# A change to a kernel

A Trainium2 kernel in Tile for eight cores. Each change is traced through the code before it is run; then its result is given, and at the end why.

## The inputs

From the reference program:

~~~python
kernel_name = 'mk_seq_preln_d1_jaxref_r8_70b0e6'
~~~

The reference program's inputs, by name, type and shape, before any split over the cores:

~~~text
L0_attn_x: bfloat16 [1, 1024, 256]
L0_attn_Wq: bfloat16 [256, 256]
L0_attn_bq: bfloat16 [256]
L0_attn_Wk: bfloat16 [256, 256]
L0_attn_bk: bfloat16 [256]
L0_attn_Wv: bfloat16 [256, 256]
L0_attn_bv: bfloat16 [256]
L0_attn_Wo: bfloat16 [256, 256]
L0_attn_bo: bfloat16 [256]
L0_ffn_gate_w: bfloat16 [256, 768]
L0_ffn_up_w: bfloat16 [256, 768]
L0_ffn_down_w: bfloat16 [768, 256]
L0_ffn_gate_scale: bfloat16 [768]
L0_ffn_up_scale: bfloat16 [768]
L0_ffn_down_scale: bfloat16 [256]
~~~

## The kernel

This version passes the check below.

~~~python
import numpy as np
import ml_dtypes
from contextlib import ExitStack
import concourse.bass as bass
from concourse import mybir
from concourse.libnrt import CoreAddress, get_dma_mask_from_physical, logical_to_physical_core_id
BF = mybir.dt.bfloat16
F32 = mybir.dt.float32
I16 = mybir.dt.int16
ALU = mybir.AluOpType
ACTF = mybir.ActivationFunctionType
NORM2_MAX = 240.0 ** 2
G8 = [list(range(8))]
ALL8 = ("core_a", "core_b", "hbm")
NH, E, FI = 16, 256, 768
def input_shard_spec():
    return {"L0_attn_x": (None, ALL8, None)}
def _const_tables():
    hm = np.zeros((128, 8, 128), np.float32)
    for p in range(128):
        hm[p, p // 16] = 1.0
    d = np.arange(128) % 16
    theta = np.power(10000.0, -(d // 2 * 2).astype(np.float64) / 16.0).astype(np.float32)
    sign = np.where(d % 2 == 0, -1.0, 1.0)
    slot = np.arange(128)
    per = []
    for r in range(8):
        mask = (slot[:, None] <= 8 * np.arange(16)[None, :] + r).astype(np.float64)
        ang = ((128 * r + slot)[None, :].astype(np.float32) * theta[:, None]).astype(np.float64)
        per.append(np.concatenate([np.cos(ang), np.sin(ang) * sign[:, None], mask], axis=1))
    b = lambda a: a.astype(ml_dtypes.bfloat16)
    cen = (np.eye(256) - 1.0 / 256).reshape(2, 128, 256).transpose(1, 0, 2).reshape(128, 512)
    shm = np.where(np.arange(1031)[None, :] - 7 <= 8 * slot[:, None], 0.0, -1e30)
    return b(shm), b(np.concatenate([hm.reshape(128, 1024), cen], axis=1)), b(np.concatenate(per, axis=0))
def kernel(tc, ins, outs):
    nc = tc.nc
    out = outs[0]
    shm_np, hm_np, tab_np = _const_tables()
    shm_d = nc.inline_tensor(shm_np, name="shifted_mask")
    hm_d = nc.inline_tensor(hm_np, name="head_tab")
    tab_d = nc.inline_tensor(tab_np, name="core_tab")
    V, S, P, G, SP = nc.vector, nc.scalar, nc.tensor, nc.gpsimd, nc.sync
    with ExitStack() as st:
        sb = st.enter_context(tc.sbuf_pool(name="sb", bufs=1))
        ps = st.enter_context(tc.psum_pool(name="ps", bufs=1))
        T = lambda shape, dt, name: sb.tile(shape, dt, name=name)
        B = lambda bank, shape, dt, name, off=0: ps.tile(shape, dt, name=name, offset=2048 * bank + off)
        st.enter_context(tc.manual_schedule())
        x_sb = T([128, E], BF, "x_sb"); xs = T([128, 2, E], BF, "xs"); xq_sb = T([128, 2, E], BF, "xq_sb"); bob = T([128, E], BF, "bob")
        tab = T([128, 272], BF, "tab"); ident = T([128, 128], BF, "ident"); hmc = T([128, 1536], BF, "hmc")
        hmx = hmc[:, 0:1024].rearrange("p (h q) -> p h q", h=8)
        cen = hmc[:, 1024:1536].rearrange("p (t e) -> p t e", t=2)
        wk = T([128, 2, E], BF, "wk"); wq = T([128, 2, E], BF, "wq")
        wv = T([128, 2, E], BF, "wv"); wo = T([128, 2, E], BF, "wo")
        brow = T([128, 3, E], BF, "brow"); brs = T([128, 2, E], BF, "brs"); scl = T([128, 384], BF, "scl"); uscol = T([128, 1], BF, "uscol"); usb = T([128, 1], F32, "usb")
        fw = T([128, 768], BF, "fw")
        wt = lambda n: ins[n][:, :].rearrange("(t p) e -> p t e", p=128)
        row = lambda n: ins[n][:].rearrange("(o f) -> o f", o=1)
        V.memset(brow[:], 0.0)
        SP.dma_start(out=x_sb[:], in_=ins["L0_attn_x"][0])
        SP.dma_start(out=bob[:], in_=row("L0_attn_bo").broadcast_to([128, E]))
        S.dma_start(out=wq[:], in_=wt("L0_attn_Wq"))
        S.dma_start(out=wk[:], in_=wt("L0_attn_Wk"))
        for i, b in enumerate(("bq", "bk", "bv")):
            G.dma_start(out=brow[0:1, i, :], in_=row("L0_attn_" + b))
        pid = SP.partition_id()
        S.dma_start(out=wv[:], in_=wt("L0_attn_Wv"))
        SP.dma_start(out=tab[:], in_=tab_d[bass.ds(pid * 128, 128), :])
        SP.dma_start(out=hmc[:], in_=hm_d[:, :])
        SP.dma_start(out=wo[:], in_=wt("L0_attn_Wo"))
        ti = SP.snap(pid * 3 // 4)
        SP.dma_start(out=fw[:, 0:256].rearrange("p (k c) -> p k c", k=2), in_=wt("L0_ffn_gate_w").rearrange("p k (t c) -> t p k c", t=6)[bass.ds(ti, 1)].rearrange("o p k c -> (o p) k c"))
        SP.dma_start(out=fw[:, 256:512].rearrange("p (k c) -> p k c", k=2), in_=wt("L0_ffn_up_w").rearrange("p k (t c) -> t p k c", t=6)[bass.ds(ti, 1)].rearrange("o p k c -> (o p) k c"))
        SP.dma_start(out=fw[:, 512:768], in_=ins["L0_ffn_down_w"][bass.ds(ti * 128, 128), :])
        SP.dma_start(out=scl[:, 0:128], in_=row("L0_ffn_gate_scale")[:, bass.ds(ti * 128, 128)].broadcast_to([128, 128]))
        SP.dma_start(out=uscol[:], in_=ins["L0_ffn_up_scale"][bass.ds(ti * 128, 128)].rearrange("(f o) -> f o", o=1))
        SP.dma_start(out=scl[:, 128:384], in_=row("L0_ffn_down_scale").broadcast_to([128, E]))
        mask = tab[:, 256:272]
        negm = T([128, 1024], BF, "negm")
        dz = T([128, 512], BF, "dz"); V.memset(dz[:], 0.0)
        mhalf = T([128, 1], F32, "mhalf"); V.memset(mhalf[:], -0.5)
        dum = T([128, 1], F32, "dum")
        S.activation(dum[:], mhalf[:], ACTF.Exp)
        onef = T([128, 128], BF, "onef"); V.memset(onef[:], 1.0)
        ones = onef[0:1, :]
        G.affine_select(out=ident[:], in_=onef[:], compare_op=ALU.is_equal, fill=0.0, base=0, pattern=[[-1, 128]], channel_multiplier=1)
        vp = T([128, NH, 17], BF, "vp")
        V.memset(vp[:, :, 16:17], 1.0)
        Pt = [T([128, 8, 128], BF, "P%d" % R) for R in range(8)]
        V.memset(Pt[4][:, :, 0:64], 0.0)
        V.memset(brs[:], 0.0)
        for R in (1, 2, 3):
            V.memset(Pt[R][:, :, 0:16 * R], 0.0)
        dmy = B(7, [128, 512], F32, "dmy")
        def spin(n, w=512, d=None):
            for _ in range(n):
                P.matmul((d or dmy)[:, 0:w], lhsT=dz[:, 0:128], rhs=dz[:, 0:w], start=True, stop=True)
        def ln_stats(src, nm):
            stt = T([128, 6], F32, nm + "s"); mv = T([128, 2], F32, nm + "mv")
            ve = T([128, 1], F32, nm + "ve"); rs = T([128, 1], F32, nm + "rs")
            V.bn_stats(stt[:], src)
            V.bn_aggr(mv[:], stt[:])
            V.tensor_scalar(ve[:], mv[:, 1:2], 1e-5, None, ALU.add)
            G.tensor_tensor(rs[:], ve[:], mhalf[:], ALU.pow)
            return mv, rs
        def ln_apply(dst, src, st_):
            V.tensor_scalar(dst, src, st_[0][:, 0:1], st_[1][:], ALU.subtract, ALU.mult)
        swp = lambda ap: ap.rearrange("p (i s) -> p i s", s=2)[:, :, ::-1]
        def w_transpose(p, w, t):
            for k in range(2):
                P.transpose(p[:, k, :], w[:, t, k * 128:(k + 1) * 128], ident[:])
        def bias_mm(p, bi, half):
            for s in range(2):
                P.matmul(p[:, s, :], lhsT=(brs if s else brow)[:, bi, half * 128:half * 128 + 128], rhs=onef[:], start=(s == 0), stop=False, skip_group_check=True)
        def proj(p, wT, half):
            for s in range(2):
                for k in range(2):
                    P.matmul(p[:, s, :], lhsT=wT[half][s][:, k, :], rhs=xnT[:, k, :], start=False, stop=(k == 1), skip_group_check=True)
        kg = [T([128, 8, 128], BF, "kg%d" % i) for i in range(2)]
        qg = [T([128, 128], BF, "qg%d" % i) for i in range(2)]
        vg = T([128, 8, NH * 17], BF, "vg")
        wgl = T([128, 8, 768], BF, "wgl")
        ng = T([128, 8, 32], BF, "ng")
        ccm = tc.collective(replica_groups=G8, shared_outs=[xq_sb[:], kg[0][0:64], kg[0][64:128], qg[0][:], qg[1][:], kg[1][:], vg[:], ng[:], wgl[:]], sems=8)
        cc = ccm.__enter__()
        sems = cc.sems
        arriving = {}
        def bcast(i, dst, src, **kw):
            inc, dsts = arriving.get(i, (0, []))
            arriving[i] = (inc + cc.remote_dma_broadcast_einops(dst, src, remote_sem=sems[i], **kw), dsts + [dst])
        def acquire(i):
            cc.wait_inc(sems[i], arriving[i][0], acquire=arriving[i][1])
        wTs = {n: [[T([128, 2, 128], BF, "%sT%d%d" % (n, t, s)) for s in range(2)] for t in range(2)] for n in ("wq", "wk")}
        def evac_half(n, t, p):
            S.copy(wTs[n][t][0][:], p[:])
            S.copy(wTs[n][t][1][:].rearrange("p k (i s) -> p k i s", s=2), p[:].rearrange("p k (i s) -> p k i s", s=2)[:, :, :, ::-1])
        spin(5)
        stk = ln_stats(x_sb[:], "lnk")
        xn = T([128, E], BF, "xn"); xnT = T([128, 2, 128], BF, "xnT")
        for R in (7, 6):
            G.memset(Pt[R][:, :, 0:16 * R], 0.0)
        ln_apply(xn[:], x_sb[:], stk)
        V.tensor_copy(brs[0:1].rearrange("p k (i s) -> p (k i) s", s=2), swp(brow[0:1, 0:2, :].rearrange("p k f -> p (k f)")))
        pwT = [B(i, [128, 2, 128], BF, "pw%d" % i) for i in range(4)]
        wl = (("wq", 0, wq), ("wk", 0, wk), ("wq", 1, wq), ("wk", 1, wk))
        def w_prep(i):
            n, t, w = wl[i]
            w_transpose(pwT[i], w, t)
            evac_half(n, t, pwT[i])
        w_prep(0)
        spin(1, 256)
        w_prep(1)
        w_prep(2)
        pq = [B(4, [128, 2, 128], F32, "pq0"), B(0, [128, 2, 128], F32, "pq1")]
        pk = [B(5, [128, 2, 128], F32, "pk0"), B(1, [128, 2, 128], F32, "pk1")]
        xp = B(6, [128, 2, 128], BF, "xp")
        for k in range(2):
            P.transpose(xp[:, k, :], xn[:, k * 128:(k + 1) * 128], ident[:])
        sxb = T([128, 1], F32, "sxb"); mxb = T([128, 1], F32, "mxb")
        V.scalar_tensor_tensor(xs[:, 0, :], x_sb[:], 1.0, bob[:], ALU.mult, ALU.add, accum_out=sxb[:])
        V.tensor_copy(xnT[:], xp[:])
        V.tensor_scalar(mxb[:], sxb[:], 1.0 / E, None, ALU.mult)
        V.tensor_scalar(xs[:, 1, :], xs[:, 0, :], mxb[:], None, ALU.subtract)
        bcast(0, xq_sb[:].rearrange("p t e -> p (t e)"), xs[:].rearrange("p t e -> p (t e)"), rearrange="R (c S) f -> S (R c) f", sizes={"c": 16, "S": 8})
        fe = T([128, 768], BF, "fe"); fq = T([128, 768], BF, "fq")
        w_prep(3)
        bias_mm(pq[0], 0, 0)
        bias_mm(pk[0], 1, 0)
        kT = [T([128, 128], BF, "kT%d" % i) for i in range(2)]
        qs = [T([128, 8, 16], BF, "qs%d" % i) for i in range(2)]
        t_ = {}
        def rmul(p, nm):
            t_[nm] = T([128, 2, 128], BF, "r" + nm)
            V.tensor_tensor(t_[nm][:], p[:], tab[:, 0:256].rearrange("p (s q) -> p s q", s=2), ALU.mult)
        def radd(dst, nm):
            r = (lambda ap: ap.rearrange("p (c s) -> p c s", s=8)) if nm[0] == "q" else (lambda ap: ap)
            V.tensor_tensor(dst, r(t_[nm][:, 0, :]), r(t_[nm][:, 1, :]), ALU.add)
        A2A = dict(rearrange="R p (S c) -> S p (R c)", sizes={"S": 8, "c": 16})
        qbd = [[T([128, 4, 128], BF, "qbd%d%d" % (i, g)) for g in range(2)] for i in range(2)]
        def expand(half):
            for hg in range(2):
                V.tensor_tensor(qbd[half][hg][:], qg[half][:].unsqueeze(1).broadcast_to([128, 4, 128]), hmx[:, 4 * hg:4 * hg + 4, :], ALU.mult)
        proj(pq[0], wTs["wq"], 0)
        rmul(pq[0], "q0")
        proj(pk[0], wTs["wk"], 0)
        rmul(pk[0], "k0")
        radd(qs[0][:].rearrange("p s c -> p c s"), "q0")
        radd(kT[0][:], "k0")
        bcast(1, qg[0][:], qs[0][:].rearrange("p s c -> p (s c)"), **A2A)
        for i, rows in enumerate((slice(0, 64), slice(64, 128))):
            bcast(2 + i, kg[0][rows], kT[0][rows, :], repeat="R p f -> S p R f")
        wvT = T([128, 2, E], BF, "wvT"); woT = T([128, 2, E], BF, "woT"); woc = T([128, 2, E], BF, "woc")
        pwv = B(6, [128, 2, 2, 128], BF, "pwv")
        for t in range(2):
            w_transpose(pwv[:, t], wv, t)
        S.copy(wvT[:].rearrange("p k (t f) -> p t k f", t=2), pwv[:])
        bias_mm(pq[1], 0, 1)
        bias_mm(pk[1], 1, 1)
        proj(pq[1], wTs["wq"], 1)
        rmul(pq[1], "q1")
        proj(pk[1], wTs["wk"], 1)
        rmul(pk[1], "k1")
        acquire(1)
        expand(0)
        pwo = B(2, [128, 2, 2, 128], BF, "pwo"); pwc = B(6, [128, 2, E], F32, "pwc")
        for t in range(2):
            w_transpose(pwo[:, t], wo, t)
        S.copy(woT[:].rearrange("p k (t f) -> p t k f", t=2), pwo[:])
        pv = B(7, [128, E], F32, "pv")
        P.matmul(pv[:], lhsT=onef[:], rhs=brow[:, 2, :], start=True, stop=False)
        for k in range(2):
            P.matmul(pv[:], lhsT=xnT[:, k, :], rhs=wvT[:, k, :], start=False, stop=(k == 1))
        for k in range(2):
            for t in range(2):
                P.matmul(pwc[:, k, :], lhsT=wo[:, t, k * 128:(k + 1) * 128], rhs=cen[:, t, :], start=(t == 0), stop=(t == 1))
        S.copy(vp[:, :, 0:16], pv[:].rearrange("p (h d) -> p h d", d=16))
        S.copy(woc[:], pwc[:])
        bcast(0, vg[:], vp[:].rearrange("p h d -> p (h d)"), repeat="R p f -> S p R f")
        radd(qs[1][:].rearrange("p s c -> p c s"), "q1")
        radd(kT[1][:], "k1")
        bcast(7, qg[1][:], qs[1][:].rearrange("p s c -> p (s c)"), **A2A)
        bcast(4, kg[1][:], kT[1][:], repeat="R p f -> S p R f")
        G.memset(Pt[5][:, :, 0:80], 0.0)
        nrm = T([128, 32], BF, "nrm"); sq = [T([128, 128], BF, "sq%d" % i) for i in range(4)]
        for i, v in enumerate((kT[0][:], kT[1][:], qs[0][:].rearrange("p s c -> p (s c)"), qs[1][:].rearrange("p s c -> p (s c)"))):
            G.tensor_tensor(sq[i][:], v, v, ALU.mult)
        V.tensor_scalar(fe[:].bitcast(I16), fw[:].bitcast(I16), 0x7F80, None, ALU.bitwise_and)
        V.tensor_scalar(fe[:], fe[:], 2.0 ** -6, 24.0, ALU.max, ALU.mult)
        G.tensor_copy(usb[:], uscol[:])
        xbc = xq_sb[:, 1, :]
        def x_bo(p):
            P.matmul(p, lhsT=ident[:], rhs=xq_sb[:, 0, :], start=True, stop=True)
        po = [B(6, [128, 8, 17], F32, "po0"), None]
        def po_zero(half):
            P.matmul(po[half][:].rearrange("p h d -> p (h d)"), lhsT=dz[:, 0:128], rhs=dz[:, 0:136], start=True, stop=True)
        f2 = lambda t: t[:, 0:256].rearrange("p (k c) -> p k c", k=2)
        round_ops = [
            lambda: V.tensor_tensor(fw[:], fw[:], fe[:], ALU.add),
            lambda: (G.tensor_tensor(fw[:, 0:256], fw[:, 0:256], fe[:, 0:256], ALU.subtract),
                     G.tensor_tensor(fw[:, 512:768], fw[:, 512:768], fe[:, 512:768], ALU.subtract),
                     G.tensor_tensor(fq[:, 256:512], fw[:, 256:512], fe[:, 256:512], ALU.subtract)),
            lambda: V.tensor_tensor(f2(fq), f2(fw), scl[:, 0:128].unsqueeze(1).broadcast_to([128, 2, 128]), ALU.mult),
            lambda: V.scalar_tensor_tensor(fq[:, 512:768], fw[:, 512:768], usb[:], scl[:, 128:384], ALU.mult, ALU.mult),
        ]
        chunks = [(0, c) for c in ((4,), (0,), (1, 7), (2, 6), (3, 5))] + [(1, c) for c in ((0,), (1, 7), (2, 6), (3, 5), (4,))]
        SLB = (4, 2, 0)
        sviews = {}
        def smm(c):
            half, Rs = chunks[c]
            one = Rs == (4,)
            Sp = B(SLB[c % 3], [128, 2, 256 if one else 512], F32, "S%d" % c)
            off = 0
            views = []
            for R in Rs:
                w = 128 - 16 * R
                for hg in range(2):
                    P.matmul(Sp[:, hg, off:off + 4 * w].rearrange("p (h q) -> p h q", h=4), lhsT=kg[half][:, R, :],
                             rhs=qbd[half][hg][:, :, 16 * R:], start=c != 9 or hg == 0, stop=True, skip_group_check=c == 9)
                for hg in range(2 if c == 9 else 0):
                    P.matmul(Sp[:, hg, off:off + 4 * w].rearrange("p (h q) -> p h q", h=4)[:, :, 0:16], lhsT=ident[:], rhs=mneg[:], start=False, stop=True, skip_group_check=True)
                views.append((R, Sp[:, :, off:off + 4 * w].rearrange("p g (h q) -> p g h q", h=4)))
                off += 4 * w
            sviews[c] = views
        def smm_split(c, hg):
            R, rows = chunks[c][1][0], slice(0, 128 if hg else 64)
            w = 128 - 16 * R
            Sp = B(SLB[c] + hg, [128, 4, w], F32, "S%d%d" % (c, hg))
            P.matmul(Sp[:], lhsT=kg[0][rows, R, :], rhs=qbd[0][hg][rows, :, 16 * R:], start=True, stop=True)
            sviews[c, hg] = Sp
        def exps_split(c, hg):
            R = chunks[c][1][0]
            S.activation(Pt[R][:, 4 * hg:4 * hg + 4, 16 * R:], sviews[c, hg][:], ACTF.Exp, scale=0.25)
        def exps(c):
            for R, v in sviews[c]:
                S.activation(Pt[R][:, :, 16 * R:].rearrange("p (g h) q -> p g h q", g=2), v, ACTF.Exp, scale=0.25)
        def masks(c):
            for R in chunks[c][1]:
                dg = Pt[R][:, :, 16 * R:16 * R + 16]
                V.tensor_tensor(dg, dg, mask.unsqueeze(1).broadcast_to([128, 8, 16]), ALU.mult)
        def scores(c):
            smm(c); exps(c); masks(c)
        def pvs(c):
            half, Rs = chunks[c]
            for R in Rs:
                for h in range(8):
                    P.matmul(po[half][:, h, :], lhsT=Pt[R][:, h, :], rhs=vg[:, R, (half * 8 + h) * 17:(half * 8 + h + 1) * 17],
                             start=False, stop=True, skip_group_check=True)
        oT = T([128, 2, 128], BF, "oT")
        def safe_attention():
            sm = T([128, 1024], F32, "sm"); pb = T([128, 1024], BF, "pb"); pbT = T([128, 8, 128], BF, "pbT")
            rm = T([128, 1], F32, "rm"); nb = T([128, 1], F32, "nb")
            for half in range(2):
                pof = B(4, [128, 8, 17], F32, "pof%d" % half)
                P.matmul(pof[:].rearrange("p h d -> p (h d)"), lhsT=dz[:, 0:128], rhs=dz[:, 0:136], start=True, stop=True)
                for h in range(8):
                    Sf = B(0, [128, 1024], F32, "Sf%d%d" % (half, h))
                    for b in range(2):
                        P.matmul(Sf[:, 512 * b:512 * b + 512], lhsT=qbd[half][h // 4][:, h % 4, :],
                                 rhs=kg[half][:, 4 * b:4 * b + 4, :].rearrange("p r k -> p (r k)"), start=True, stop=True)
                    for b in range(2):
                        V.tensor_tensor(sm[:, 512 * b:512 * b + 512], Sf[:, 512 * b:512 * b + 512], negm[:, 512 * b:512 * b + 512], ALU.add)
                    V.tensor_reduce(rm[:], sm[:], mybir.AxisListType.X, ALU.max)
                    V.tensor_scalar(nb[:], rm[:], -0.25, None, ALU.mult)
                    S.activation(pb[:], sm[:], ACTF.Exp, bias=nb[:], scale=0.25)
                    ptf = B(2, [128, 8, 128], BF, "ptf%d%d" % (half, h))
                    for R in range(8):
                        P.transpose(ptf[:, R, :], pb[:, 128 * R:128 * R + 128], ident[:])
                    V.tensor_copy(pbT[:], ptf[:])
                    for R in range(8):
                        P.matmul(pof[:, h, :], lhsT=pbT[:, R, :], rhs=vg[:, R, (half * 8 + h) * 17:(half * 8 + h + 1) * 17],
                                 start=False, stop=True, skip_group_check=True)
                rd = T([128, 8], F32, "rdf%d" % half); on = T([128, 8, 16], BF, "onf%d" % half)
                V.reciprocal(rd[:], pof[:, :, 16])
                V.tensor_tensor(on[:], pof[:, :, 0:16], rd[:].unsqueeze(2).broadcast_to([128, 8, 16]), ALU.mult)
                opf = B(2, [128, 128], BF, "opf%d" % half)
                P.transpose(opf[:], on[:].rearrange("p h d -> p (h d)"), ident[:])
                V.tensor_copy(oT[:, half, :], opf[:])
            for i in (None, 0, 1):
                x1c(i)
                x1cc(i)
                x1(0, i)
                x1(1, i)
        def normalise(half):
            rd = T([128, 8], F32, "rd%d" % half); on = T([128, 8, 16], BF, "on%d" % half)
            V.reciprocal(rd[:], po[half][:, :, 16])
            V.tensor_tensor(on[:], po[half][:, :, 0:16], rd[:].unsqueeze(2).broadcast_to([128, 8, 16]), ALU.mult)
            return on
        def o_transpose(half, on):
            P.transpose(op[half], on[:].rearrange("p h d -> p (h d)"), ident[:])
            V.tensor_copy(oT[:, half, :], op[half])
        mneg = T([128, 4, 16], BF, "mneg")
        acquire(2)
        smm_split(0, 0)
        smm_split(1, 0)
        exps_split(0, 0)
        exps_split(1, 0)
        acquire(3)
        smm_split(0, 1)
        smm_split(1, 1)
        exps_split(0, 1)
        exps_split(1, 1)
        po_zero(0)
        smm(2)
        masks(0)
        round_ops[0]()
        masks(1)
        pn = B(7, [128, 32], F32, "pn")
        for i in range(4):
            P.matmul(pn[:, 8 * i:8 * i + 8], lhsT=sq[i][:], rhs=hmx[:, :, 0], start=True, stop=True)
        V.tensor_copy(nrm[:], pn[:])
        bcast(5, ng[:], nrm[:], repeat="R p f -> S p R f")
        acquire(7)
        expand(1)
        round_ops[1]()
        smm(3)
        exps(2)
        V.memset(negm[0:1, 0:1], 0.0)
        SP.dma_start(out=negm[:], in_=shm_d[:, bass.ds(7 - pid, 1024)])
        acquire(0)
        pvs(0)
        smm(4)
        exps(3)
        masks(2)
        pvs(1)
        acquire(4)
        smm(5)
        exps(4)
        pvs(2)
        smm(6)
        exps(5)
        masks(3)
        acquire(5)
        nm = T([128, 32], BF, "nm"); nmx = T([16, 2], F32, "nmx"); okf = T([16, 1], BF, "okf"); thr = T([16, 1], F32, "thr")
        flag = T([1, 1], mybir.dt.int32, "flag")
        V.memset(thr[:], NORM2_MAX)
        G.tensor_scalar(mneg[:], mask.unsqueeze(1).broadcast_to([128, 4, 16]), 1.0, 1e30, ALU.subtract, ALU.mult)
        V.tensor_reduce(nm[:], ng[:].rearrange("p r c -> p c r"), mybir.AxisListType.X, ALU.max)
        round_ops[2]()
        round_ops[3]()
        bcast(6, wgl[:], fq[:], repeat="R p f -> S p R f")
        exps(6)
        ptn = B(7, [16, 2, 128], BF, "ptn")
        for i in range(2):
            P.transpose(ptn[:, i, :], nm[:, 16 * i:16 * i + 16], ident[:])
        masks(4)
        V.tensor_reduce(nmx[:], ptn[:], mybir.AxisListType.X, ALU.max)
        V.scalar_tensor_tensor(okf[:], nmx[:, 0:1], nmx[:, 1:2], thr[:], ALU.mult, ALU.is_le)
        pvs(3)
        smm(7)
        exps(7)
        pvs(4)
        pfl = B(7, [1, 1], F32, "pfl")
        P.matmul(pfl[:], lhsT=okf[:], rhs=onef[0:16, 0:1], start=True, stop=True)
        V.tensor_copy(flag[:], pfl[:])
        on0 = normalise(0)
        masks(5)
        smm(8)
        exps(8)
        po[1] = B(7, [128, 8, 17], F32, "po1")
        po_zero(1)
        t6 = B(6, [128, 512], F32, "t6")
        op = [t6[:, 256:320].bitcast(BF), None]
        pvs(5)
        masks(6)
        o_transpose(0, on0)
        acquire(6)
        ccm.__exit__(None, None, None)
        yg = T([128, 8, E], BF, "yg")
        cc2 = st.enter_context(tc.collective(replica_groups=G8, shared_outs=[yg[:]], sems=3))
        smm(9)
        exps(9)
        pvs(6)
        masks(7)
        pvs(7)
        masks(8)
        pvs(8)
        pvs(9)
        pcc = B(3, [128, 512], F32, "pcc")
        pc = B(5, [128, 2, 128], F32, "pc")
        pw = [t6[:, 0:128], None]
        V.memset(pcc[:, 256:257], (256 * 1e-5) ** 0.5)
        on1 = normalise(1)
        def x1c(half):
            for k in range(2):
                cols = slice(k * 128, k * 128 + 128)
                if half is None:
                    P.matmul(pc[:, k, :], lhsT=xq_sb[:, 1, cols], rhs=ident[:], start=k == 0, stop=True, skip_group_check=True)
                else:
                    P.matmul(pc[:, k, :], lhsT=woc[:, half, cols], rhs=oT[:, half, :], start=False, stop=True, skip_group_check=True)
        def x1cc(half):
            if half is None:
                P.matmul(pcc[:, 0:256], lhsT=ident[:], rhs=xq_sb[:, 1, :], start=True, stop=True, skip_group_check=True)
            else:
                P.matmul(pcc[:, 0:256], lhsT=oT[:, half, :], rhs=woc[:, half, :], start=False, stop=True, skip_group_check=True)
        def x1(c, half):
            cols = slice(c * 128, c * 128 + 128)
            if half is None:
                P.matmul(pw[c], lhsT=ident[:], rhs=xq_sb[:, 0, cols], start=True, stop=True, skip_group_check=True)
            else:
                P.matmul(pw[c], lhsT=oT[:, half, :], rhs=woT[:, half, cols], start=False, stop=True, skip_group_check=True)
        for i in (None, 0):
            x1c(i)
        for i in (None, 0):
            x1cc(i)
        for i in (None, 0):
            x1(0, i)
        op[1] = B(4, [128, 128], BF, "op1")[:]
        o_transpose(1, on1)
        pw[1] = B(7, [128, 128], F32, "pwb")[:]
        for i in (None, 0):
            x1(1, i)
        fl = nc.values_load(flag[:], engines=[mybir.EngineType.PE, mybir.EngineType.Activation, mybir.EngineType.DVE, mybir.EngineType.Pool], min_val=0, max_val=16)
        x1c(1)
        x1cc(1)
        for c in range(2):
            x1(c, 1)
        y = T([128, E], BF, "y")
        def ffn(x):
            S.activation(dum[:], mhalf[:], ACTF.Silu)
            spin(1, 512, B(1, [128, 512], F32, "dmy2" + x))
            hT = T([128, 2, 128], BF, "hT" + x)
            for k in range(2):
                V.tensor_copy(hT[:, k, :], pc[:, k, :])
            sq2 = T([128, 257], BF, "sq2" + x); ve2 = T([128, 1], F32, "ve2" + x); rs2 = T([128, 1], F32, "rs2" + x)
            S.activation(sq2[:], pcc[:, 0:257], ACTF.Square, scale=1.0 / 16, accum_out=ve2[:])
            G.tensor_tensor(rs2[:], ve2[:], mhalf[:], ALU.pow)
            wsl = (wgl[:, 0:1], wgl[:, 2:4], wgl[:, 4:7:2], wgl[:, 7:8])
            fbank = tbank = (2, 0, 1, 4)
            pgu = [B(fbank[g], [128, 2, w.shape[1], 128], F32, "pgu%d" % g + x) for g, w in enumerate(wsl)]
            for gs in ((0, 1), (2,), (3,)):
                for k in range(2):
                    for g in gs:
                        for u in range(2):
                            P.matmul(pgu[g][:, u], lhsT=hT[:, k, :], rhs=wsl[g][:, :, u * 256 + k * 128:u * 256 + (k + 1) * 128], start=(k == 0 and u == 0), stop=True, skip_group_check=True)
            sgs, pfs = [], []
            for g, w in enumerate(wsl):
                n = w.shape[1]
                sg = T([128, n, 128], F32, "sg%d" % g + x); f = T([128, n, 128], BF, "f%d" % g + x)
                S.activation(sg[:], pgu[g][:, 0], ACTF.Silu, scale=rs2[:])
                V.scalar_tensor_tensor(f[:], pgu[g][:, 1], rs2[:], sg[:], ALU.mult, ALU.mult)
                sgs.append(f)
            def f_transpose(g):
                n = wsl[g].shape[1]
                pf = B(tbank[g], [128, n, 128], BF, "pf%d" % g + x); fT = T([128, n, 128], BF, "fT%d" % g + x)
                for t in range(n):
                    P.transpose(pf[:, t, :], sgs[g][:, t, :], ident[:])
                (S.copy if g < 3 else V.tensor_copy)(fT[:], pf[:])
                pfs.append(fT)
            def down(g):
                for t in range(wsl[g].shape[1]):
                    for c in range(2):
                        P.matmul(pw[c], lhsT=pfs[g][:, t, :], rhs=wsl[g][:, t, 512 + 128 * c:640 + 128 * c], start=False, stop=True, skip_group_check=True)
            f_transpose(0)
            f_transpose(1)
            f_transpose(2)
            down(0)
            f_transpose(3)
            down(1)
            down(2)
            down(3)
            V.tensor_copy(y[:, 0:128], pw[0])
            S.copy(y[:, 128:256], pw[1])
        with tc.If(fl < 16, preferred_fallthrough_block=False) as cmp:
            safe_attention()
            ffn("s")
        with cmp.Else():
            ffn("f")
        cut = (0, 48, 96, 128)
        eng = mybir.EngineType
        for arm in tc.SwitchCoreId([eng.Pool, eng.SP], n=512):
            rank = arm.logical % 8
            phys = [logical_to_physical_core_id(arm.logical - rank + r, arm.node_id_4) for r in range(8)]
            if rank:
                to = CoreAddress.from_physical(phys[0])
                for a in range(3):
                    rows = slice(cut[a], cut[a + 1])
                    cc2.remote_dma(yg[rows, rank, :], y[rows, :], remote_sem=cc2.sems[a], pid=to.pnc, routing_id=to.rid,
                                   dma_engine_mask=get_dma_mask_from_physical(phys[rank], phys[0]))
            else:
                cc2.wait_entry_barrier(synchronizes=[yg[:]])
                own = out[0].rearrange("(j r) e -> j r e", r=8)
                SP.dma_start(out=own[:, 0, :], in_=y[:])
                n = sum(get_dma_mask_from_physical(p, phys[0]).bit_count() for p in phys[1:])
                for a in range(3):
                    rows = slice(cut[a], cut[a + 1])
                    cc2.wait_inc(cc2.sems[a], n, acquire=[yg[rows]])
                    SP.dma_start(out=own[rows, 1:8, :], in_=yg[rows, 1:8, :])
~~~

## The check

Each version is built for the chip and then run in the instruction-level simulator with its race detector on. The run must end, and the outputs must be finite and agree with the reference within bounds. A version can fail by a data race, a semaphore race, a deadlock, NaN or inf, wrong values, a read of memory that it has not written, or a refusal by the build. The simulator fills memory that was never written with NaN and refuses most reads of bytes that still belong to an earlier tile. Tile gives a tile its slot at its first write; tiles of one tag take their slots in the order in which the code first writes them, while other ready work may be reordered; a deadlock over slots is found when the kernel is built.

## Change 1, to the kernel above

~~~diff
--- before.py
+++ after.py
@@ -119,9 +119,9 @@
         kg = [T([128, 8, 128], BF, "kg%d" % i) for i in range(2)]
         qg = [T([128, 128], BF, "qg%d" % i) for i in range(2)]
         vg = T([128, 8, NH * 17], BF, "vg")
-        wgl = T([128, 8, 768], BF, "wgl")
+        gug = T([128, 8, 512], BF, "gug"); o1g = T([128, 8, 256], BF, "o1g"); dng = T([128, 8, E], BF, "dng")
         ng = T([128, 8, 32], BF, "ng")
-        ccm = tc.collective(replica_groups=G8, shared_outs=[xq_sb[:], kg[0][0:64], kg[0][64:128], qg[0][:], qg[1][:], kg[1][:], vg[:], ng[:], wgl[:]], sems=8)
+        ccm = tc.collective(replica_groups=G8, shared_outs=[xq_sb[:], kg[0][0:64], kg[0][64:128], qg[0][:], qg[1][:], kg[1][:], vg[:], ng[:], gug[:], o1g[:], dng[:]], sems=9)
         cc = ccm.__enter__()
         sems = cc.sems
         arriving = {}
@@ -215,12 +215,12 @@
                 P.matmul(pwc[:, k, :], lhsT=wo[:, t, k * 128:(k + 1) * 128], rhs=cen[:, t, :], start=(t == 0), stop=(t == 1))
         S.copy(vp[:, :, 0:16], pv[:].rearrange("p (h d) -> p h d", d=16))
         S.copy(woc[:], pwc[:])
+        G.memset(Pt[5][:, :, 0:80], 0.0)
         bcast(0, vg[:], vp[:].rearrange("p h d -> p (h d)"), repeat="R p f -> S p R f")
         radd(qs[1][:].rearrange("p s c -> p c s"), "q1")
         radd(kT[1][:], "k1")
         bcast(7, qg[1][:], qs[1][:].rearrange("p s c -> p (s c)"), **A2A)
         bcast(4, kg[1][:], kT[1][:], repeat="R p f -> S p R f")
-        G.memset(Pt[5][:, :, 0:80], 0.0)
         nrm = T([128, 32], BF, "nrm"); sq = [T([128, 128], BF, "sq%d" % i) for i in range(4)]
         for i, v in enumerate((kT[0][:], kT[1][:], qs[0][:].rearrange("p s c -> p (s c)"), qs[1][:].rearrange("p s c -> p (s c)"))):
             G.tensor_tensor(sq[i][:], v, v, ALU.mult)
@@ -237,13 +237,26 @@
         round_ops = [
             lambda: V.tensor_tensor(fw[:], fw[:], fe[:], ALU.add),
             lambda: (G.tensor_tensor(fw[:, 0:256], fw[:, 0:256], fe[:, 0:256], ALU.subtract),
-                     G.tensor_tensor(fw[:, 512:768], fw[:, 512:768], fe[:, 512:768], ALU.subtract),
-                     G.tensor_tensor(fq[:, 256:512], fw[:, 256:512], fe[:, 256:512], ALU.subtract)),
+                     G.tensor_tensor(fq[:, 256:512], fw[:, 256:512], fe[:, 256:512], ALU.subtract),
+                     G.tensor_tensor(fw[:, 512:768], fw[:, 512:768], fe[:, 512:768], ALU.subtract)),
             lambda: V.tensor_tensor(f2(fq), f2(fw), scl[:, 0:128].unsqueeze(1).broadcast_to([128, 2, 128]), ALU.mult),
             lambda: V.scalar_tensor_tensor(fq[:, 512:768], fw[:, 512:768], usb[:], scl[:, 128:384], ALU.mult, ALU.mult),
         ]
         chunks = [(0, c) for c in ((4,), (0,), (1, 7), (2, 6), (3, 5))] + [(1, c) for c in ((0,), (1, 7), (2, 6), (3, 5), (4,))]
         SLB = (4, 2, 0)
+        wocT = T([128, 2, 128], BF, "wocT"); o1w = T([128, 256], BF, "o1w")
+        def woc_transposed():
+            pt = B(7, [128, 2, 128], F32, "pwocT")
+            for k in range(2):
+                for t in range(2):
+                    P.matmul(pt[:, k, :], lhsT=cen[:, t, k * 128:(k + 1) * 128], rhs=wo[:, t, 128:256], start=(t == 0), stop=(t == 1))
+            V.tensor_copy(wocT[:], pt[:])
+        def o1_weights():
+            pt = B(7, [128, 256], F32, "po1w")
+            for u in range(2):
+                for k in range(2):
+                    P.matmul(pt[:, u * 128:u * 128 + 128], lhsT=wocT[:, k, :], rhs=fq[:, u * 256 + k * 128:u * 256 + (k + 1) * 128], start=(k == 0), stop=(k == 1))
+            V.tensor_copy(o1w[:], pt[:])
         sviews = {}
         def smm(c):
             half, Rs = chunks[c]
@@ -316,10 +329,16 @@
                 P.transpose(opf[:], on[:].rearrange("p h d -> p (h d)"), ident[:])
                 V.tensor_copy(oT[:, half, :], opf[:])
             for i in (None, 0, 1):
-                x1c(i)
+                if i != 1:
+                    x1c(i)
                 x1cc(i)
                 x1(0, i)
                 x1(1, i)
+            h_copy()
+            for g in range(4):
+                gu_base(g)
+                gu_o1(g)
+            stats()
         def normalise(half):
             rd = T([128, 8], F32, "rd%d" % half); on = T([128, 8, 16], BF, "on%d" % half)
             V.reciprocal(rd[:], po[half][:, :, 16])
@@ -341,9 +360,13 @@
         exps_split(1, 1)
         po_zero(0)
         smm(2)
+        woc_transposed()
         masks(0)
         round_ops[0]()
         masks(1)
+        round_ops[1]()
+        smm(3)
+        exps(2)
         pn = B(7, [128, 32], F32, "pn")
         for i in range(4):
             P.matmul(pn[:, 8 * i:8 * i + 8], lhsT=sq[i][:], rhs=hmx[:, :, 0], start=True, stop=True)
@@ -351,9 +374,6 @@
         bcast(5, ng[:], nrm[:], repeat="R p f -> S p R f")
         acquire(7)
         expand(1)
-        round_ops[1]()
-        smm(3)
-        exps(2)
         V.memset(negm[0:1, 0:1], 0.0)
         SP.dma_start(out=negm[:], in_=shm_d[:, bass.ds(7 - pid, 1024)])
         acquire(0)
@@ -361,10 +381,14 @@
         smm(4)
         exps(3)
         masks(2)
+        round_ops[2]()
+        bcast(6, gug[:], fq[:, 0:512], repeat="R p f -> S p R f")
         pvs(1)
         acquire(4)
         smm(5)
         exps(4)
+        o1_weights()
+        bcast(6, o1g[:], o1w[:], repeat="R p f -> S p R f")
         pvs(2)
         smm(6)
         exps(5)
@@ -375,9 +399,8 @@
         V.memset(thr[:], NORM2_MAX)
         G.tensor_scalar(mneg[:], mask.unsqueeze(1).broadcast_to([128, 4, 16]), 1.0, 1e30, ALU.subtract, ALU.mult)
         V.tensor_reduce(nm[:], ng[:].rearrange("p r c -> p c r"), mybir.AxisListType.X, ALU.max)
-        round_ops[2]()
         round_ops[3]()
-        bcast(6, wgl[:], fq[:], repeat="R p f -> S p R f")
+        bcast(8, dng[:], fq[:, 512:768], repeat="R p f -> S p R f")
         exps(6)
         ptn = B(7, [16, 2, 128], BF, "ptn")
         for i in range(2):
@@ -385,6 +408,8 @@
         masks(4)
         V.tensor_reduce(nmx[:], ptn[:], mybir.AxisListType.X, ALU.max)
         V.scalar_tensor_tensor(okf[:], nmx[:, 0:1], nmx[:, 1:2], thr[:], ALU.mult, ALU.is_le)
+        masks(5)
+        masks(6)
         pvs(3)
         smm(7)
         exps(7)
@@ -393,33 +418,26 @@
         P.matmul(pfl[:], lhsT=okf[:], rhs=onef[0:16, 0:1], start=True, stop=True)
         V.tensor_copy(flag[:], pfl[:])
         on0 = normalise(0)
-        masks(5)
         smm(8)
         exps(8)
+        smm(9)
         po[1] = B(7, [128, 8, 17], F32, "po1")
         po_zero(1)
         t6 = B(6, [128, 512], F32, "t6")
-        op = [t6[:, 256:320].bitcast(BF), None]
+        op = [t6[:, 256:320].bitcast(BF), t6[:, 320:384].bitcast(BF)]
         pvs(5)
-        masks(6)
+        pvs(6)
+        masks(7)
         o_transpose(0, on0)
         acquire(6)
+        acquire(8)
         ccm.__exit__(None, None, None)
         yg = T([128, 8, E], BF, "yg")
         cc2 = st.enter_context(tc.collective(replica_groups=G8, shared_outs=[yg[:]], sems=3))
-        smm(9)
         exps(9)
-        pvs(6)
-        masks(7)
-        pvs(7)
-        masks(8)
-        pvs(8)
-        pvs(9)
         pcc = B(3, [128, 512], F32, "pcc")
         pc = B(5, [128, 2, 128], F32, "pc")
         pw = [t6[:, 0:128], None]
-        V.memset(pcc[:, 256:257], (256 * 1e-5) ** 0.5)
-        on1 = normalise(1)
         def x1c(half):
             for k in range(2):
                 cols = slice(k * 128, k * 128 + 128)
@@ -438,58 +456,73 @@
                 P.matmul(pw[c], lhsT=ident[:], rhs=xq_sb[:, 0, cols], start=True, stop=True, skip_group_check=True)
             else:
                 P.matmul(pw[c], lhsT=oT[:, half, :], rhs=woT[:, half, cols], start=False, stop=True, skip_group_check=True)
-        for i in (None, 0):
-            x1c(i)
-        for i in (None, 0):
-            x1cc(i)
-        for i in (None, 0):
-            x1(0, i)
-        op[1] = B(4, [128, 128], BF, "op1")[:]
+        hT = T([128, 2, 128], BF, "hT")
+        slots = (slice(0, 1), slice(2, 4), slice(4, 7, 2), slice(7, 8))
+        width = (1, 2, 2, 1)
+        tbank = (2, 0, 1, 4)
+        pgu = [B(tbank[g], [128, 2, n, 128], F32, "pgu%d" % g) for g, n in enumerate(width)]
+        sq2 = T([128, 257], BF, "sq2"); ve2 = T([128, 1], F32, "ve2"); rs2 = T([128, 1], F32, "rs2")
+        def h_copy():
+            for k in range(2):
+                V.tensor_copy(hT[:, k, :], pc[:, k, :])
+        def gu_base(g):
+            for k in range(2):
+                for u in range(2):
+                    P.matmul(pgu[g][:, u], lhsT=hT[:, k, :], rhs=gug[:, slots[g], u * 256 + k * 128:u * 256 + (k + 1) * 128], start=(k == 0 and u == 0), stop=True, skip_group_check=True)
+        def gu_o1(g):
+            for u in range(2):
+                P.matmul(pgu[g][:, u], lhsT=oT[:, 1, :], rhs=o1g[:, slots[g], u * 128:u * 128 + 128], start=False, stop=True, skip_group_check=True)
+        def stats():
+            S.activation(sq2[:], pcc[:, 0:257], ACTF.Square, scale=1.0 / 16, accum_out=ve2[:])
+            G.tensor_tensor(rs2[:], ve2[:], mhalf[:], ALU.pow)
+        V.memset(pcc[:, 256:257], (256 * 1e-5) ** 0.5)
+        x1c(None)
+        pvs(7)
+        masks(8)
+        x1c(0)
+        pvs(8)
+        h_copy()
+        pvs(9)
+        on1 = normalise(1)
+        S.activation(dum[:], mhalf[:], ACTF.Silu)
+        gu_base(0)
+        gu_base(1)
         o_transpose(1, on1)
+        x1cc(None)
+        x1cc(0)
+        gu_base(3)
+        x1cc(1)
+        stats()
+        gu_o1(0)
+        gu_o1(1)
+        gu_base(2)
+        gu_o1(2)
+        gu_o1(3)
         pw[1] = B(7, [128, 128], F32, "pwb")[:]
-        for i in (None, 0):
-            x1(1, i)
+        for c in range(2):
+            for i in (None, 0, 1):
+                x1(c, i)
         fl = nc.values_load(flag[:], engines=[mybir.EngineType.PE, mybir.EngineType.Activation, mybir.EngineType.DVE, mybir.EngineType.Pool], min_val=0, max_val=16)
-        x1c(1)
-        x1cc(1)
-        for c in range(2):
-            x1(c, 1)
         y = T([128, E], BF, "y")
         def ffn(x):
-            S.activation(dum[:], mhalf[:], ACTF.Silu)
-            spin(1, 512, B(1, [128, 512], F32, "dmy2" + x))
-            hT = T([128, 2, 128], BF, "hT" + x)
-            for k in range(2):
-                V.tensor_copy(hT[:, k, :], pc[:, k, :])
-            sq2 = T([128, 257], BF, "sq2" + x); ve2 = T([128, 1], F32, "ve2" + x); rs2 = T([128, 1], F32, "rs2" + x)
-            S.activation(sq2[:], pcc[:, 0:257], ACTF.Square, scale=1.0 / 16, accum_out=ve2[:])
-            G.tensor_tensor(rs2[:], ve2[:], mhalf[:], ALU.pow)
-            wsl = (wgl[:, 0:1], wgl[:, 2:4], wgl[:, 4:7:2], wgl[:, 7:8])
-            fbank = tbank = (2, 0, 1, 4)
-            pgu = [B(fbank[g], [128, 2, w.shape[1], 128], F32, "pgu%d" % g + x) for g, w in enumerate(wsl)]
-            for gs in ((0, 1), (2,), (3,)):
-                for k in range(2):
-                    for g in gs:
-                        for u in range(2):
-                            P.matmul(pgu[g][:, u], lhsT=hT[:, k, :], rhs=wsl[g][:, :, u * 256 + k * 128:u * 256 + (k + 1) * 128], start=(k == 0 and u == 0), stop=True, skip_group_check=True)
             sgs, pfs = [], []
-            for g, w in enumerate(wsl):
-                n = w.shape[1]
+            for g, n in enumerate(width):
                 sg = T([128, n, 128], F32, "sg%d" % g + x); f = T([128, n, 128], BF, "f%d" % g + x)
                 S.activation(sg[:], pgu[g][:, 0], ACTF.Silu, scale=rs2[:])
                 V.scalar_tensor_tensor(f[:], pgu[g][:, 1], rs2[:], sg[:], ALU.mult, ALU.mult)
                 sgs.append(f)
             def f_transpose(g):
-                n = wsl[g].shape[1]
+                n = width[g]
                 pf = B(tbank[g], [128, n, 128], BF, "pf%d" % g + x); fT = T([128, n, 128], BF, "fT%d" % g + x)
                 for t in range(n):
                     P.transpose(pf[:, t, :], sgs[g][:, t, :], ident[:])
                 (S.copy if g < 3 else V.tensor_copy)(fT[:], pf[:])
                 pfs.append(fT)
             def down(g):
-                for t in range(wsl[g].shape[1]):
+                wd = dng[:, slots[g], :]
+                for t in range(width[g]):
                     for c in range(2):
-                        P.matmul(pw[c], lhsT=pfs[g][:, t, :], rhs=wsl[g][:, t, 512 + 128 * c:640 + 128 * c], start=False, stop=True, skip_group_check=True)
+                        P.matmul(pw[c], lhsT=pfs[g][:, t, :], rhs=wd[:, t, 128 * c:128 + 128 * c], start=False, stop=True, skip_group_check=True)
             f_transpose(0)
             f_transpose(1)
             f_transpose(2)
~~~

### Trace

1. Hunks in order.
- `wgl` becomes `gug` [128,8,512], `o1g` [128,8,256] and `dng` [128,8,256]; `sems` goes from 8 to 9.
- `G.memset(Pt[5]...)` moves ahead of `bcast(0, vg...)`.
- Two Pool subtractions swap places.
- New `wocT`, `o1w`, `woc_transposed` and `o1_weights`, both helpers in bank 7.
- `safe_attention` drops `x1c(1)` and adds `h_copy`, `gu_base`, `gu_o1`, `stats`.
- `woc_transposed`, `round_ops[1..2]`, `smm(3)` and `exps(2)` move or are added; `bcast(6)` is now called twice, and `bcast(8)` is new.
- `masks(5)`, `masks(6)`, `smm(9)` and `pvs(6)` move earlier; `op[1]` moves from bank 4 to `t6[:, 320:384]`.
- `hT`, `pgu` (banks 2, 0, 1, 4) and the statistics move out of `ffn`; `down` reads `dng`.

2. Space. The gather buffers go from 12288 to 8192+4096+4096 = 16384 bytes per partition. `wocT` and `o1w` add 512 each. `hT` and the statistics tiles are now made once instead of once per arm. Growth is small.

3. Is the algebra of the split right? `wo[p,t,e]` holds row t*128+p. `woc[j,e]` for half 1 is the sum over r of Wo[r,128+j]·cen[r,e]. `woc_transposed` takes `lhsT=cen[:, t, k*128:(k+1)*128], rhs=wo[:, t, 128:256]`, giving out[e,j], the transpose of that half. `o1_weights` contracts e through `wocT[:, k, :]` and `fq[:, u*256 + k*128:...]`, giving out[j,f] for u = 0 (gate) and 1 (up). Then `gu_o1` contracts j between `oT[:, 1, :]` and `o1g`. The sum hT·W + o1·(woc1·W) equals the old product. The extra bf16 roundings are finite and of the usual size for this kernel. Closed.

4. Is `fq` ready for the first broadcast? `round_ops[1]` writes `fq[:, 256:512]` on Pool, and `round_ops[2]` writes `fq[:, 0:256]` on Vector before `bcast(6, gug[:], fq[:, 0:512]...)`. The later `round_ops[3]` writes 512:768 only, disjoint from the DMA source still in flight, and `bcast(8, ...)` follows it. `o1w` is copied out of PSUM before its broadcast. Closed.

5. Can different increments meet a wait? `sems[6]` receives `gug` and `o1g`. `arriving[6]` sums both counts and both destinations, and its only wait is `acquire(6)`, placed after both calls. The skill on DMA warns that in-flight transfers sharing a semaphore satisfy a partial count early; here only the full total is awaited, so every increment is needed. `sems[8]` is index 8 of 9 and has one broadcast and one wait. Closed by the single total wait.

6. Cross-core cycle? The second `bcast(6)` follows `acquire(7)`, `acquire(0)` and `acquire(4)`; their broadcasts are earlier on every core. `bcast(5)` now sits after `smm(3)` and `exps(2)`, which need only kg, qg and earlier banks, and precedes `acquire(5)`. No wait precedes the send it needs on another core.

7. Bank 7 in sequence, after the warm-up's `dmy`: `pv` (read by the `vp` copy), `pwocT`, `pn`, `po1w`, `ptn`, `pfl`, `po1`, `pwb`. Each is copied out in the code before the next is written: `wocT`, `nrm`, `o1w`, `nmx`, `flag`, `normalise(1)`. In `pwocT`, k=0 is finished when k=1 clears the bank's bits, so no open sum is lost. Closed.

8. Moved scores and masks. Chunk 9 lands at SLB[0] = bank 4, one bank of 2 KiB; chunk 6 was there and `exps(6)` has been issued. `mneg` was written on Pool earlier. `masks(5)` touches Pt[0] and `masks(6)` Pt[1] and Pt[7]; `exps(5)` and `exps(6)` precede, and `pvs(1)` and `pvs(2)` had already read the half-0 values. `pvs(6)` follows `masks(6)`. For chunks 7 and 8, `masks(7)` and `masks(8)` precede their `pvs`. `pvs(9)` needs `exps(9)`, which is earlier. Closed.

9. Does the transpose in bank 6 destroy a sum? The skill on PSUM says a 2-byte transpose clears the bank's bits. `o_transpose(0)` and `o_transpose(1)` both precede the first `x1(0, ...)`, which starts with `start=True`. Afterwards only `start=False` matmuls reach `pw[0]`. `pw[1]` in bank 7 likewise has one start. Closed.

10. `pgu` accumulation. For g=1, bank 0: (k=0,u=0) starts and clears 2 KiB; (0,u=1) finds clear bits and overwrites; k=1 adds; `gu_o1(1)` adds. For g=2, bank 1, the same; g=0 and g=3 use 1 KiB of banks 2 and 4. No other start intervenes before `ffn("f")`. Prior users are S7 (2-3), S8 (0-1) and S9 (4), read by `exps(7)`, `exps(8)` and `exps(9)`.

11. `pc` in bank 5 gets None with start at k=0 only, then half 0; `h_copy` comes after `x1c(0)`, which needs `oT[:, 0]` already copied. `pcc[:, 256:257]` is memset before `x1cc(None)`; the start clears bits, not data, so column 256 survives to `stats()`, which follows `x1cc(1)`. Closed.

12. Slots: pid*3//4 gives 0,0,1,2,3,3,4,5; `slots` 0, (2,3), (4,6), 7 select shards 0 to 5. `dng[:, slots[g], :]` holds the old columns 512:768. Every read of `wgl` has been replaced. Closed.

13. The safe arm: `Sf` covers banks 0-1, `ptf` bank 2 and `pof` bank 4, all holding `pgu`. Does `ffn("s")` read clobbered sums? `gu_base(g)` restarts each bank and `gu_o1(g)` adds, after `h_copy` with only None and 0 in `pc`; values are restored. Yet `pgu` is now one tile used before the overlay, after it, and again in the Else arm, while `pf0s` overlays it in the If arm. If a fixed-offset tile is released only after all accessors, that interleaving could close a slot cycle. The printed lines do not show how fixed offsets under `manual_schedule` treat this. On the fast arm no overlay executes before `pgu` is read, so the data there are sound. Left open as the main risk.

14. Weighing: arithmetic, semaphore totals, bank bits and mask order all close. The riskiest new access is `ffn` reading `pgu` from outside the If; the restart in `gu_base(g)` with `start=(k == 0 and u == 0)` closes its values in the safe arm. The lifetime question of step 13 remains, and would show as a build-time slot deadlock. A pass is the forecast, with that reserve.

Verdict before the run: it passes the check (chance of passing: 63 in 100).

### Result

The version deadlocked.

~~~text
concourse.bass_interp.DeadlockException: Deadlock detected!
Tile pof0_694 (needed by I-695, InstMatmult from kernel.py::307) is waiting for a slot of tag 'offset=8192 bytes=2048 bufs=1 align_bytes=32' of pool 'ps' (bufs=1); all of that tag's slots are held by pgu3_578.
If the tiles on a line above must be live at the same time, raise bufs= for their tag or give some of them another tag.
If tiles on the same bytes must be live at the same time, give one of them other bytes, for example with offset= or a larger ring window.
Core 0, ins I-697, InstMatmult from kernel.py::311 deadlocked waiting for instruction I-695, InstMatmult from kernel.py::307 to start in instruction I-697
Core 0, ins I-698, InstMatmult from kernel.py::311 deadlocked waiting for instruction I-697, InstMatmult from kernel.py::311 to start in instruction I-698
Core 0, ins I-699, InstTensorTensor from kernel.py::314 deadlocked waiting for instruction I-698, InstMatmult from kernel.py::311 to complete in instruction I-699
Core 0, ins I-699, InstTensorTensor from kernel.py::314 deadlocked waiting for instruction I-697, InstMatmult from kernel.py::311 to complete in instruction I-699
Core 0, ins I-700, InstTensorTensor from kernel.py::314 deadlocked waiting for instruction I-699, InstTensorTensor from kernel.py::314 to start in instruction I-700
Core 0, ins I-701, InstTensorReduce from kernel.py::315 deadlocked waiting for instruction I-699, InstTensorTensor from kernel.py::314 to complete in instruction I-701
Core 0, ins I-701, InstTensorReduce from kernel.py::315 deadlocked waiting for instruction I-700, InstTensorTensor from kernel.py::314 to complete in instruction I-701
Core 0, ins I-702, InstTensorScalarPtr from kernel.py::316 deadlocked waiting for instruction I-701, InstTensorReduce from kernel.py::315 to complete in instruction I-702
Core 0, ins I-703, InstActivation from kernel.py::317 deadlocked waiting for in
~~~

## Why change 1 failed

Another version passed the same check. Against the failing version:

~~~diff
--- before.py
+++ after.py
@@ -303,31 +303,30 @@
             sm = T([128, 1024], F32, "sm"); pb = T([128, 1024], BF, "pb"); pbT = T([128, 8, 128], BF, "pbT")
             rm = T([128, 1], F32, "rm"); nb = T([128, 1], F32, "nb")
             for half in range(2):
-                pof = B(4, [128, 8, 17], F32, "pof%d" % half)
-                P.matmul(pof[:].rearrange("p h d -> p (h d)"), lhsT=dz[:, 0:128], rhs=dz[:, 0:136], start=True, stop=True)
+                pof = pgb[3][:, 0:136].rearrange("p (h d) -> p h d", h=8)
+                P.matmul(pgb[3][:, 0:136], lhsT=dz[:, 0:128], rhs=dz[:, 0:136], start=True, stop=True)
                 for h in range(8):
-                    Sf = B(0, [128, 1024], F32, "Sf%d%d" % (half, h))
                     for b in range(2):
-                        P.matmul(Sf[:, 512 * b:512 * b + 512], lhsT=qbd[half][h // 4][:, h % 4, :],
+                        P.matmul(pgb[1 + b][:], lhsT=qbd[half][h // 4][:, h % 4, :],
                                  rhs=kg[half][:, 4 * b:4 * b + 4, :].rearrange("p r k -> p (r k)"), start=True, stop=True)
                     for b in range(2):
-                        V.tensor_tensor(sm[:, 512 * b:512 * b + 512], Sf[:, 512 * b:512 * b + 512], negm[:, 512 * b:512 * b + 512], ALU.add)
+                        V.tensor_tensor(sm[:, 512 * b:512 * b + 512], pgb[1 + b][:], negm[:, 512 * b:512 * b + 512], ALU.add)
                     V.tensor_reduce(rm[:], sm[:], mybir.AxisListType.X, ALU.max)
                     V.tensor_scalar(nb[:], rm[:], -0.25, None, ALU.mult)
                     S.activation(pb[:], sm[:], ACTF.Exp, bias=nb[:], scale=0.25)
-                    ptf = B(2, [128, 8, 128], BF, "ptf%d%d" % (half, h))
+                    ptf = pgb[0][:].bitcast(BF).rearrange("p (r k) -> p r k", r=8)
                     for R in range(8):
                         P.transpose(ptf[:, R, :], pb[:, 128 * R:128 * R + 128], ident[:])
-                    V.tensor_copy(pbT[:], ptf[:])
+                    V.tensor_copy(pbT[:], ptf)
                     for R in range(8):
                         P.matmul(pof[:, h, :], lhsT=pbT[:, R, :], rhs=vg[:, R, (half * 8 + h) * 17:(half * 8 + h + 1) * 17],
                                  start=False, stop=True, skip_group_check=True)
                 rd = T([128, 8], F32, "rdf%d" % half); on = T([128, 8, 16], BF, "onf%d" % half)
                 V.reciprocal(rd[:], pof[:, :, 16])
                 V.tensor_tensor(on[:], pof[:, :, 0:16], rd[:].unsqueeze(2).broadcast_to([128, 8, 16]), ALU.mult)
-                opf = B(2, [128, 128], BF, "opf%d" % half)
-                P.transpose(opf[:], on[:].rearrange("p h d -> p (h d)"), ident[:])
-                V.tensor_copy(oT[:, half, :], opf[:])
+                opf = pgb[0][:, 0:64].bitcast(BF)
+                P.transpose(opf, on[:].rearrange("p h d -> p (h d)"), ident[:])
+                V.tensor_copy(oT[:, half, :], opf)
             for i in (None, 0, 1):
                 if i != 1:
                     x1c(i)
@@ -460,7 +459,8 @@
         slots = (slice(0, 1), slice(2, 4), slice(4, 7, 2), slice(7, 8))
         width = (1, 2, 2, 1)
         tbank = (2, 0, 1, 4)
-        pgu = [B(tbank[g], [128, 2, n, 128], F32, "pgu%d" % g) for g, n in enumerate(width)]
+        pgb = [B(bank, [128, 512], F32, "pgu%d" % g) for g, bank in enumerate(tbank)]
+        pgu = [pgb[g][:, 0:256 * n].rearrange("p (u n c) -> p u n c", u=2, n=n) for g, n in enumerate(width)]
         sq2 = T([128, 257], BF, "sq2"); ve2 = T([128, 1], F32, "ve2"); rs2 = T([128, 1], F32, "rs2")
         def h_copy():
             for k in range(2):
@@ -513,10 +513,10 @@
                 sgs.append(f)
             def f_transpose(g):
                 n = width[g]
-                pf = B(tbank[g], [128, n, 128], BF, "pf%d" % g + x); fT = T([128, n, 128], BF, "fT%d" % g + x)
+                pf = pgb[g][:, 0:64 * n].bitcast(BF).rearrange("p (n c) -> p n c", n=n); fT = T([128, n, 128], BF, "fT%d" % g + x)
                 for t in range(n):
                     P.transpose(pf[:, t, :], sgs[g][:, t, :], ident[:])
-                (S.copy if g < 3 else V.tensor_copy)(fT[:], pf[:])
+                (S.copy if g < 3 else V.tensor_copy)(fT[:], pf)
                 pfs.append(fT)
             def down(g):
                 wd = dng[:, slots[g], :]
~~~

The message names the rule: `pof0` needs the slot `offset=8192 bytes=2048 bufs=1` of pool `ps`, and `pgu3` holds it. 8192 is 2048·4, bank 4. Change 1 made `pgu` once, outside the branch: `pgu = [B(tbank[g], [128, 2, n, 128], F32, "pgu%d" % g) ...]`, with `tbank = (2, 0, 1, 4)`, so `pgu3` is in bank 4. `gu_base(3)` writes it before the If. Inside the If, `safe_attention` asks for another tile there: `pof = B(4, [128, 8, 17], F32, "pof%d" % half)`. But `pgu3` is used again later, by `gu_base(3)` and `gu_o1(3)` at the end of `safe_attention` and by `ffn`. Its release depends on those uses, which stand behind the `pof` matmul in program order. The one slot never frees, and the chain from the first matmul follows.

The repair allocates one full-bank tile per bank, `pgb`, and makes `pgu`, `pof`, the score area, `ptf`, `opf` and `pf` views of it. No second tile competes, and the same-bank uses are ordered as accesses of one tile. That removes the cycle rather than hiding a report: `gu_base` with `start` rebuilds the sums after the scratch use. The same conflict, for banks 0 and 1 (`Sf`) and bank 2 (`ptf`, `opf`), lay behind `pof`.

On a chip. The build stops while the instructions are being ordered, so no program exists and nothing reaches a chip.

The trace in hindsight. Step 13 reached the cause: "that interleaving could close a slot cycle", naming `pof` in bank 4. It then left it open and said the printed lines do not show how fixed offsets are treated. With the rule that step 13 itself supposes, that a tile is released only after all its accessors, they show enough: `ps` has `bufs=1`, and `gu_base(3)` stands both before and after `B(4, ..., "pof%d")`. The check printed with the kernel adds that a slot deadlock is found at build. The reassurance that "on the fast arm no overlay executes" was beside the point, since both arms are ordered at build. In the kernel before change 1 `pgu` was made inside `ffn`, after the scratch tiles of `safe_attention` had their last use, so each slot changed hands in order. Step 14 ranked a certain build-time cycle as a reserve. The `pf0s` that step 13 singles out for the If arm is a later overlay; `pof0`, from the `pof` it also lists, comes first. Step 10 checked only fast-arm users of the banks. Step 9 also counted the fast arm alone: `safe_attention` starts `pw[0]` and `pw[1]` a second time through `x1(0, None)` and `x1(1, None)`, which is harmless because it rebuilds both sums.

To carry over. When a PSUM tile at a fixed offset in a `bufs=1` pool is hoisted out of a branch, list every other tile on that bank in both arms: if one is first written between two uses of the hoisted tile, and the later use has to wait behind that write (here by the order that `manual_schedule` fixes), the slot cannot free and the build deadlocks.
